# Layer-normalised causal attention with decay, followed by a ternary-weight quantised layer

A Trainium2 kernel in Tile, and a series of changes to it. Each change is traced through the code, then its result is given.

The banded path handles 16 chunks of 512 rows: TensorE forms q, k and v of the next chunk from seven block products each, while scores, exponentials and value sums of the present chunk run in units of four heads. Each pass of the loop over `u` interleaves these products with generators for the normalisation of later rows (`norm`) and for the layers after attention (`rest_a`, `rest_b`). Matmul results other than the scores and value sums pass through three single-slot PSUM tags, which `Banks` hands out by name (`bank(held)`, `bank(one)`, `bank(two)`) or in turn. VectorE and ScalarE read them out to SBUF, and GpSimd prepares block sums and masks there. Tile orders all engines from the accesses and gives a slot to its next tile only after the readers of the earlier one.

## The inputs

The reference program's inputs, by name, type and shape:

~~~text
L0_attn_x: float32 [8, 1024, 512]
L0_attn_Wq: float32 [512, 512]
L0_attn_bq: float32 [512]
L0_attn_Wk: float32 [512, 512]
L0_attn_bk: float32 [512]
L0_attn_Wv: float32 [512, 512]
L0_attn_bv: float32 [512]
L0_attn_Wo: float32 [512, 512]
L0_attn_bo: float32 [512]
L0_ffn_weight: float32 [512, 512]
~~~

## The kernel

This version passes the check below. Parts that the changes do not touch are left out, as marked.

~~~python
import math
from contextlib import ExitStack
import concourse.bass as bass
import concourse.tile as tile
from concourse import mybir
from concourse.masks import make_identity
from concourse._compat import with_exitstack
F32 = mybir.dt.float32
BF16 = mybir.dt.bfloat16
I32 = mybir.dt.int32
AF = mybir.ActivationFunctionType
ALU = mybir.AluOpType
AX = mybir.AxisListType
P = 128
B, T, D = 8, 1024, 512
H, HD = 16, 32
KD = D // P
CT = 512
NCHUNK = T // CT
TPC = CT // P
HPG = P // HD
NG = H // HPG
EPS = 1e-5
SCALE_MIN = 1e-5
QPOS = 7.0
MASKED = -3.0e38
ROUND = 12582912.0
ROOT_HD = math.sqrt(HD)
SLACK = 1.01
BAND_LIMIT = 12.5
NORM, REST = 4, 14
# ... lines 32 to 47 left out
):
    nc = tc.nc
    PSUM = bass.MemoryType.PSUM
    xf = x.rearrange("b t d -> (b t) d")
    of = out.rearrange("b t d -> (b t) d")
    const = ctx.enter_context(tc.tile_pool(name="const", bufs=1))
    ident = const.tile([P, P], F32, name="ident")
    make_identity(nc, ident)
    ident_bf = const.tile([P, P], BF16, name="ident_bf")
    nc.vector.tensor_copy(ident_bf, ident)
    neghalf = const.tile([P, TPC], F32, name="neghalf")
    nc.gpsimd.memset(neghalf, -0.5)
    round_col = const.tile([P, 1], F32, name="round_col")
    nc.gpsimd.memset(round_col, ROUND)
    half1 = const.tile([P, 1], F32, name="half1")
    nc.gpsimd.memset(half1, 0.5)
    ones = const.tile([P, P], F32, name="ones")
    nc.gpsimd.memset(ones, 1.0)
    decay_cols = const.tile([P, 2, 2], F32, name="decay_cols")
# ... lines 67 to 76 left out
    head_rows = const.tile([P, HD], BF16, name="head_rows")
# ... lines 78 to 80 left out
    bq_sb = const.tile([P, KD], F32, name="bq_sb")
    bk_sb = const.tile([P, KD], F32, name="bk_sb")
    bvT_sb = const.tile([P, KD], F32, name="bvT_sb")
    had_sb = const.tile([P, P], F32, name="had_sb")
    had0_sb = const.tile([P, P], F32, name="had0_sb")
    bqk_step = const.tile([P, 2, 2], F32, name="bqk_step")
    bo2 = const.tile([P, D], F32, name="bo2")
    allmax = const.tile([P, 1], F32, name="allmax")
    nc.gpsimd.memset(allmax, 0.0)
    ternT = const.tile([P, KD, D], BF16, name="ternT")
    wscale_row = const.tile([P, D], F32, name="wscale_row")
    def rstd_of(small, var, n, name):
        r = small.tile([P, n], F32, tag=f"rstd{n}", name=name)
# ... lines 94 to 96 left out
    def stats(small, src, name):
        st = small.tile([P, 6], F32, tag="st", name=f"st_{name}")
        mv = small.tile([P, 2], F32, tag="mv", name=f"mv_{name}")
# ... lines 100 to 102 left out
    def norm_in(pools, row0, xnT, t, name):
        xc = pools.row.tile([P, D], F32, tag="xc", name=f"xc_{name}", bufs=2)
# ... lines 105 to 108 left out
        xn = pools.row.tile([P, D], F32, tag="w", name=f"xn_{name}", bufs=1)
        nmr = pools.small.tile([P, 1], F32, tag="nmr", name=f"nmr_{name}")
# ... lines 111 to 114 left out
        pt = pools.ps_m.tile([P, KD, P], F32, tag="pm", name=f"xnT_ps_{name}")
# ... lines 116 to 119 left out
    def project(pools, name, lhs, rhs):
        ps = pools.ps_m.tile([P, D], F32, tag="pm", name=f"{name}_ps")
# ... lines 122 to 124 left out
    def project_qk(pools, which, w, bias_sb, dst, xnT, o, n):
        osl = slice(o * P, (o + 1) * P)
        ps = project(pools, f"{which}_{n}_{o}", lambda k: w[:, k, osl], lambda k: xnT[:, k, :])
        nc.scalar.activation(dst[:, o, :], ps, AF.Identity, bias=bias_sb[:, o : o + 1])
    def project_v(pools, w, v, xnT, t, n):
        tsl = slice(t * P, (t + 1) * P)
        ps = project(pools, f"v_{n}_{t}", lambda k: xnT[:, k, tsl], lambda k: w[:, k, :])
        nc.scalar.copy(v[:, t, :], ps)
    def rest(pools, n, row0, oT, warm=(0, 0, 0), last=False, made=None, homes=("wT", "qi")):
        row, small = pools.row, pools.small
        yield
        xr = row.tile([P, D], F32, tag="u3" if last else "xr", name=f"xr_{n}", bufs=1)
# ... lines 137 to 142 left out
        else:
            y = row.tile([P, D], F32, tag="y", name=f"y_{n}", bufs=2)
# ... lines 145 to 147 left out
        ca = small.tile([P, 1], F32, tag="ca", name=f"ca_{n}")
        nc.gpsimd.tensor_scalar(ca, mva[:, 0:1], ra, -1.0, ALU.mult, ALU.mult)
        yield
        x1 = row.tile([P, D], F32, tag="x1", name=f"x1_{n}", bufs=3)
        nc.vector.scalar_tensor_tensor(x1, y, ra, xr, ALU.mult, ALU.add)
        half = D // 2
        u = row.tile([P, D], F32, tag=homes[0], name=f"u_{n}", bufs=1)
# ... lines 155 to 157 left out
        w = row.tile([P, 2, 2, P], F32, tag="w", name=f"w_{n}", bufs=1)
# ... lines 159 to 161 left out
        pt = pools.ps_m.tile([P, KD, P], F32, tag="pm", name=f"wT_ps_{n}")
# ... lines 163 to 166 left out
        wT = row.tile([P, KD, P], F32, tag=homes[0], name=f"wT_{n}", bufs=1)
        nc.scalar.copy(wT, pt)
        yield
        xh = pools.ps_m.tile([P, D], F32, tag="pm", name=f"h_{n}_ps")
# ... lines 171 to 180 left out
        var = small.tile([P, 1], F32, tag="var", name=f"var_{n}")
# ... lines 182 to 184 left out
        rb = small.tile([P, 1], F32, tag="rstd1", name=f"rstd_b_{n}")
# ... lines 186 to 188 left out
        sc = small.tile([P, 1], F32, tag="sc", name=f"sc_{n}")
# ... lines 190 to 192 left out
        isc = small.tile([P, 1], F32, tag="isc", name=f"isc_{n}")
# ... lines 194 to 196 left out
        qf = row.tile([P, D], F32, tag=homes[0], name=f"qf_{n}", bufs=1)
        nc.scalar.activation(qf, xh, AF.Identity, bias=round_col, scale=isc)
        qi = row.tile([P, D], BF16, tag=homes[1], name=f"qi_{n}", bufs=1)
        nc.vector.tensor_scalar(qi, qf, ROUND, QPOS, ALU.subtract, ALU.min)
        yield
        pq = pools.ps_m.tile([P, KD, P], BF16, tag="pm", name=f"qiT_ps_{n}")
# ... lines 203 to 206 left out
        qiT = row.tile([P, KD, P], BF16, tag=homes[1], name=f"qiT_{n}", bufs=1)
# ... lines 208 to 211 left out
        y2 = row.tile(
# ... lines 213 to 218 left out
        cc = small.tile([P, 1], F32, tag="cc", name=f"cc_{n}")
# ... lines 220 to 240 left out
    class Banks:
        def __init__(self, pool):
            self.pool, self.turn, self.named = pool, 0, None
        def tile(self, shape, dtype, tag, name):
            at, self.named = self.turn if self.named is None else self.named, None
            self.turn = (at + 1) % 3
            return self.pool.tile(shape, dtype, tag=f"{tag}{at}", name=name)
    def band():
        es = ExitStack()
        pools = Pools()
        pools.row = es.enter_context(tc.tile_pool(name="row", bufs=2))
        pools.small = es.enter_context(tc.tile_pool(name="small", bufs=4))
        big = es.enter_context(tc.tile_pool(name="big", bufs=2))
        wts = es.enter_context(tc.tile_pool(name="wts", bufs=1))
        pools.ps_m = Banks(es.enter_context(tc.tile_pool(name="ps_m", bufs=1, space=PSUM)))
        ps_s = es.enter_context(tc.tile_pool(name="ps_s", bufs=1, space=PSUM))
        ps_a = es.enter_context(tc.tile_pool(name="ps_a", bufs=1, space=PSUM))
        small, row = pools.small, pools.row
        class Chunk:
            def __init__(self, at):
                self.at = at
                self.b, self.c = divmod(at, NCHUNK)
                self.n = f"{self.b}_{self.c}"
                self.made = [None, None]
        def norm_tile(ch, t):
            if t == 0:
                ch.xnT = big.tile([P, KD, CT], F32, tag="xnT", name=f"xnT_{ch.n}")
            r0 = ch.b * T + ch.c * CT + t * P
            return norm_in(pools, slice(r0, r0 + P), ch.xnT, t, f"{ch.n}_{t}")
        def norms_of(ch, which, srcs):
            ps = pools.ps_m.tile([P, CT], F32, tag="pm", name=f"n{which}_{ch.n}")
# ... lines 272 to 276 left out
        def largest_of(ch, which, ps):
            m = small.tile([P, 1], F32, tag=f"m{which}", name=f"m{which}_{ch.n}")
            nc.vector.tensor_reduce(m, ps, AX.X, ALU.max)
            return m
        def squares(ch, which, src):
            sq = row.tile([P, KD, CT], BF16, tag="sq", name=f"sq{which}_{ch.n}", bufs=1)
# ... lines 283 to 285 left out
        HB = 2
        HW = HB * P
        class Weight:
            def __init__(self, w, name):
                self.w, self.name = w, name
                self.a11, self.a12 = w[:, :HB, :HW], w[:, HB:, :HW]
                self.a21, self.a22 = w[:, :HB, HW:], w[:, HB:, HW:]
            def combine(self):
                made = []
                for i in (1, 2, 4):
                    made.append(wts.tile([P, HB, HW], F32, name=f"{self.name}_s{i}"))
                s1, s2, s4 = made
                nc.gpsimd.tensor_tensor(s1, self.a21, self.a22, ALU.add)
                nc.gpsimd.tensor_tensor(s2, s1, self.a11, ALU.subtract)
                nc.gpsimd.tensor_tensor(s4, self.a12, s2, ALU.subtract)
                self.parts = {1: self.a11, 2: self.a12, 3: s4, 5: s1, 6: s2}
            def replace(self, engine=nc.gpsimd):
                engine.tensor_tensor(self.a21, self.a11, self.a21, ALU.subtract)
                engine.tensor_scalar(self.a22, self.a22, -1.0, None, ALU.mult)
                self.parts.update({4: self.a22, 7: self.a21})
        class Projections:
            ORDER = (1, 2, 6, 7, 5, 3, 4)
            def __init__(self, ch, before):
                self.ch, self.before, self.done, self.undrained = ch, before, 0, []
                x = ch.xnT
                self.parts = {1: x[:, :HB, :HW], 2: x[:, HB:, :HW], 3: x[:, HB:, HW:]}
                ch.qT = big.tile([P, KD, CT], F32, tag="qT", name=f"qT_{ch.n}")
                ch.kT = big.tile([P, KD, CT], F32, tag="kT", name=f"kT_{ch.n}")
                ch.v = big.tile([P, TPC, D], F32, tag="v", name=f"v_{ch.n}")
            def combine(self, which, engine=nc.gpsimd):
                x = self.ch.xnT
                b11, b12 = x[:, :HB, :HW], x[:, :HB, HW:]
                b21, b22 = x[:, HB:, :HW], x[:, HB:, HW:]
                if which == 0:
                    t = big.tile([P, KD, HB, HW], F32, tag="T", name=f"T_{self.ch.n}", bufs=1)
                    self.t = t
                    engine.tensor_tensor(t[:, 0], b12, b11, ALU.subtract)
                    engine.tensor_tensor(t[:, 1], b22, t[:, 0], ALU.subtract)
                    self.parts.update({5: t[:, 0], 6: t[:, 1]})
                elif which == 1:
                    engine.tensor_tensor(self.t[:, 2], b22, b12, ALU.subtract)
                    self.parts[7] = self.t[:, 2]
                else:
                    engine.tensor_tensor(self.t[:, 3], self.t[:, 1], b21, ALU.subtract)
                    self.parts[4] = self.t[:, 3]
            def product(self):
                kind, at = divmod(self.done, len(self.ORDER))
                self.done += 1
                which = self.ORDER[at]
                name = f"{'qkv'[kind]}{which}_{ch.n}"
                w, x = weights[kind].parts[which], self.parts[which]
                ps = pools.ps_m.tile([P, HB, HW], F32, tag="pm", name=f"{name}_ps")
                for o in range(HB):
                    osl = slice(o * P, (o + 1) * P)
                    for i in range(HB):
                        a, b = (x, w) if kind == 2 else (w, x)
                        nc.tensor.matmul(
                            ps[:, o, :], a[:, i, osl], b[:, i, :], start=(i == 0), stop=(i == HB - 1)
                        )
                self.undrained.append((kind, which, ps, name))
            def drain(self):
                ch = self.ch
                kind, which, ps, name = self.undrained.pop(0)
                dst = (ch.qT, ch.kT, ch.v)[kind]
                lo, hi = slice(0, HB), slice(HB, KD)
                left, right = slice(0, HW), slice(HW, 2 * HW)
                c11, c22 = dst[:, lo, left], dst[:, hi, right]
                c12, c21 = dst[:, lo, right], dst[:, hi, left]
                if kind == 2:
                    c12, c21 = c21, c12
                if which == 1:
                    self.u = row.tile([P, HB, HW], F32, tag="u2", name=f"u2_{name}", bufs=1)
                    if kind == 2:
                        nc.scalar.copy(self.u, ps)
                    else:
                        for o in range(HB):
                            nc.scalar.activation(
                                self.u[:, o, :],
                                ps[:, o, :],
                                AF.Identity,
                                bias=(bq_sb, bk_sb)[kind][:, o : o + 1],
                            )
                elif which == 2:
                    nc.vector.tensor_tensor(c11, ps, self.u, ALU.add)
                elif which == 6:
                    nc.vector.tensor_tensor(self.u, ps, self.u, ALU.add)
                elif which == 7:
                    self.u3 = row.tile([P, HB, HW], F32, tag="u3", name=f"u3_{name}", bufs=1)
                    if kind == 2:
                        nc.vector.tensor_tensor(self.u3, ps, self.u, ALU.add)
                    else:
                        for o in range(HB):
                            nc.vector.scalar_tensor_tensor(
                                self.u3[:, o, :],
                                ps[:, o, :],
                                bqk_step[:, kind, o : o + 1],
                                self.u[:, o, :],
                                ALU.add,
                                ALU.add,
                            )
                elif which == 5:
                    nc.vector.tensor_tensor(c22, ps, self.u3, ALU.add)
                    nc.vector.tensor_tensor(self.u, ps, self.u, ALU.add)
                elif which == 4:
                    nc.vector.tensor_tensor(c21, ps, self.u3, ALU.add)
                else:
                    nc.vector.tensor_tensor(c12, ps, self.u, ALU.add)
            def square(self):
                ch = self.ch
                self.sq = squares(ch, "k", ch.kT) if self.done >= 14 else squares(ch, "q", ch.qT)
            def bound(self):
                self.which = "q" if self.done < 14 else "k"
                self.norms = norms_of(self.ch, self.which, self.sq)
            def largest(self):
                if self.which == "q":
                    self.ch.mq = largest_of(self.ch, "q", self.norms)
                else:
                    self.ch.mk = largest_of(self.ch, "k", self.norms)
                    self.multiply()
            def multiply(self):
                ch, before = self.ch, self.before
                if ch.c:
                    mk = small.tile([P, 1], F32, tag="mkb", name=f"mkb_{ch.n}")
                    nc.vector.tensor_tensor(mk, ch.mk, before.mk, ALU.max)
                    mb = small.tile([P, 1], F32, tag="mb", name=f"mb_{ch.n}")
# ... lines 411 to 415 left out
                m2 = small.tile([P, 1], F32, tag="m2", name=f"m2_{ch.n}")
                nc.vector.tensor_tensor(m2, ch.mq, mk, ALU.mult)
                self.diag = diagonal(m2, ch.n)
            def shift(self, engine=nc.gpsimd):
                ch = self.ch
                shift = small.tile([P, 1], F32, tag="shift", name=f"shift_{ch.n}")
                nc.gpsimd.tensor_tensor(shift, spread_max(self.diag, ch.n), half1, ALU.pow)
                engine.tensor_scalar(shift, shift, -SLACK, -0.5, ALU.mult, ALU.add)
                engine.tensor_scalar(shift, shift, ROUND, None, ALU.add)
                engine.tensor_scalar(shift, shift, ROUND, None, ALU.subtract)
                ch.bias = small.tile([P, 2, 2], F32, tag="bias", name=f"bias_{ch.n}")
                engine.tensor_scalar(ch.bias, decay_cols, shift, None, ALU.add)
        class Output:
            def __init__(self, ch, half):
                x = ch.oT[half]
                self.n = f"{ch.n}_{half}"
                self.b11, self.b12 = x[:, :HB, :P], x[:, :HB, P:]
                self.b21, self.b22 = x[:, HB:, :P], x[:, HB:, P:]
                self.y = [None, None]
                ch.made[half] = self
            def combine(self, which):
                if which == 0:
                    self.t0 = row.tile([P, HB, P], F32, tag="t0", name=f"t0_{self.n}", bufs=1)
                    nc.gpsimd.tensor_tensor(self.t0, self.b12, self.b11, ALU.subtract)
                elif which == 1:
                    self.t1 = row.tile([P, HB, P], F32, tag="t1", name=f"t1_{self.n}", bufs=1)
                    nc.gpsimd.tensor_tensor(self.t1, self.b22, self.t0, ALU.subtract)
                    nc.gpsimd.tensor_tensor(self.b12, self.b22, self.b12, ALU.subtract)
                    self.parts = {
                        1: self.b11, 2: self.b21, 3: self.b22, 5: self.t0, 6: self.t1, 7: self.b12,
                    }
                else:
                    nc.vector.tensor_tensor(self.b21, self.t1, self.b21, ALU.subtract)
                    self.parts[4] = self.b21
            def products(self, *which):
                name = "_".join(map(str, which))
                ps = pools.ps_m.tile([P, 2, HW], F32, tag="pm", name=f"o{name}_{self.n}_ps")
                for at, i in enumerate(which):
                    for k in range(HB):
                        nc.tensor.matmul(
                            ps[:, at, :],
                            self.parts[i][:, k, :],
                            wo.parts[i][:, k, :],
                            start=(k == 0),
                            stop=(k == HB - 1),
                        )
                self.ps = {i: ps[:, at, :] for at, i in enumerate(which)}
            def drain(self, which):
                ps = self.ps[which]
                left, right = slice(0, HW), slice(HW, D)
                add = nc.vector.tensor_tensor
                if which in (2, 5):
                    tt = which // 5
                    self.y[tt] = row.tile(
                        [P, D], F32, tag="y", name=f"y_{self.n}_{tt}", bufs=2
                    )
                if which == 1:
                    self.u = row.tile([P, HW], F32, tag="ou", name=f"ou_{self.n}", bufs=1)
                    add(self.u, ps, bo2[:, left], ALU.add)
                elif which == 2:
                    add(self.y[0][:, left], ps, self.u, ALU.add)
                elif which == 6:
                    add(self.u, ps, self.u, ALU.add)
                    self.u3 = row.tile([P, HW], F32, tag="ou3", name=f"ou3_{self.n}", bufs=1)
                    add(self.u3, self.u, bo2[:, right], ALU.add)
                elif which == 7:
                    add(self.u3, ps, self.u3, ALU.add)
                elif which == 4:
                    add(self.y[0][:, right], ps, self.u3, ALU.add)
                elif which == 5:
                    add(self.y[1][:, right], ps, self.u3, ALU.add)
                    add(self.u, ps, self.u, ALU.add)
                else:
                    add(self.y[1][:, left], ps, self.u, ALU.add)
        def diagonal(col, n):
            diag = row.tile([P, P], F32, tag="diag", name=f"diag_{n}", bufs=1)
            nc.vector.tensor_scalar(diag, ident, col, None, ALU.mult)
            return diag
        def spread_max(diag, n):
            ps = pools.ps_m.tile([P, P], F32, tag="pm", name=f"m_ps_{n}")
            nc.tensor.matmul(ps, ones, diag, start=True, stop=True)
            m = small.tile([P, 1], F32, tag="spread", name=f"spread_{n}")
            nc.vector.tensor_reduce(m, ps, AX.X, ALU.max)
            return m
        class Unit:
            def __init__(self, ch, before, u):
                self.ch, self.before = ch, before
                self.half, self.g = divmod(u, NG)
                self.oT = ch.oT[self.half]
                self.n = f"{ch.n}_{self.half}_{self.g}"
                self.first = ch.c == 0 and self.half == 0
                self.both = None
            def keys(self, which):
                m = 2 * self.half + which
                return (self.before, TPC - 1) if m < 0 else (self.ch, m)
            PARTS = ((0, 0, 2 * P, P), (-1, 0, P, 0), (1, P, P, 3 * P))
            HALF = P // 2
            HALVES = (
                (0, 0, 0, 3), (0, 1, 1, 3), (1, 0, 2, 2), (-1, 1, 0, 2), (-1, 0, 0, 1), (1, 1, 3, 1),
            )
            def parts(self):
                return [p for p in self.PARTS if not (self.first and p[0] < 0)]
            def scores(self):
                ch, g = self.ch, self.g
                q0 = 2 * self.half * P
                hp = self.HALF
                column = {which: sc - qc for which, qc, _, sc in self.PARTS}
                for which, half, first, count in self.HALVES:
                    if self.first and which < 0:
                        continue
                    kc, at = self.keys(which)
                    k0, c0, c1 = at * P + half * hp, first * hp, (first + count) * hp
                    for hh in range(HPG):
                        hsl = slice(hh * HD, (hh + 1) * HD)
                        nc.tensor.matmul(
                            s[half * hp : (half + 1) * hp, hh, column[which] + c0 : column[which] + c1],
                            kc.kT[hsl, g, k0 : k0 + hp],
                            ch.qT[hsl, g, q0 + c0 : q0 + c1],
                            start=True,
                            stop=True,
                            skip_group_check=True,
                        )
                pr = big.tile([P, HPG, 2, 2, P], F32, tag="pr", name=f"pr_{self.n}")
                s5 = s.rearrange("p h (r o c) -> p h r o c", r=2, o=2)
                for own in range(2):
                    r0 = 1 if self.first and not own else 0
                    for h in range(2):
                        cols = slice(h * P // 2, (h + 1) * P // 2)
                        nc.scalar.activation(
                            pr[:, :, r0:, own, cols],
                            s5[:, :, r0:, own, cols],
                            AF.Exp,
                            bias=ch.bias[:, own, h : h + 1],
                        )
                self.pr = pr
            def mask(self):
                own = self.pr[:, :, :, 1, :]
                nc.gpsimd.affine_select(
                    out=own,
                    in_=own,
                    compare_op=ALU.is_ge,
                    fill=0.0,
                    base=0,
                    pattern=[[0, HPG], [0, 2], [1, P]],
                    channel_multiplier=-1,
                )
            def add_keys(self, engine=nc.gpsimd):
                self.both = big.tile([P, HPG, 2, P], F32, tag="both", name=f"both_{self.n}", bufs=1)
                pr, r0 = self.pr, 1 if self.first else 0
                engine.tensor_tensor(
                    self.both[:, :, r0:], pr[:, :, r0:, 0, :], pr[:, :, r0:, 1, :], ALU.add
                )
                if self.first:
                    nc.gpsimd.tensor_copy(self.both[:, :, 0], pr[:, :, 0, 1, :])
            def values(self):
                av = ps_a.tile([P, 2, 2 * P], F32, tag="av", name=f"av_{self.n}")
                pr = self.pr.rearrange("p h r o c -> p h (r o c)")
                parts = self.parts()
                for at_part, (which, qc, w, sc) in enumerate(parts):
                    kc, at = self.keys(which)
                    for hh in range(HPG):
                        h = self.g * HPG + hh
                        nc.tensor.matmul(
                            av[hh * HD : (hh + 1) * HD, 0, qc : qc + w],
                            kc.v[:, at, h * HD : (h + 1) * HD],
                            pr[:, hh, sc : sc + w],
                            start=(at_part == 0),
                            stop=(at_part == len(parts) - 1),
                            skip_group_check=True,
                        )
                of = [None] if self.both else (1, 0)
                for at_part, own in enumerate(of):
                    for hh in range(HPG):
                        nc.tensor.matmul(
                            av[hh * HD : (hh + 1) * HD, 1, :],
                            ones[:, :HD],
                            self.both[:, hh].rearrange("p r c -> p (r c)")
                            if own is None
                            else self.pr[:, hh, :, own],
                            start=(at_part == 0),
                            stop=(at_part == len(of) - 1),
                            skip_group_check=True,
                        )
                self.av = av
            def divide(self):
                av = self.av
                nblk = 2 * P // HD
                st = row.tile([P, nblk, HD], F32, tag="st", name=f"sumT_{self.n}", bufs=1)
                nc.vector.transpose(st.rearrange("p b c -> p (b c)"), av[:, 1, :])
                rc = small.tile([P, nblk], F32, tag="rc", name=f"rc_{self.n}")
                nc.vector.reciprocal(rc, st[:, :, 0])
                rn = row.tile([P, nblk, HD], F32, tag="st", name=f"rn_{self.n}", bufs=1)
                nc.vector.transpose(rn, rc.unsqueeze(2).to_broadcast([P, nblk, HD]))
                nc.vector.tensor_tensor(
                    self.oT[:, self.g, :], av[:, 0, :], rn.rearrange("p b c -> p (b c)"), ALU.mult
                )
        s = ps_s.tile([P, HPG, 4 * P], F32, name="s")
# ... lines 613 to 615 left out
        WARM = {1: (24, 2, 6), 2: (0, 2, 6), 3: (8, 2, 4), 4: (8, 2, 0), 5: (8, 2, 0)}
        LEFT = TPC + 2
# ... lines 618 to 632 left out
        def bank(at):
            pools.ps_m.named = at
        x0 = big.tile([P, TPC, D], F32, tag="pr", name="x0")
# ... lines 636 to 643 left out
        warm = ps_a.tile([P, 2, 2 * P], F32, tag="av", name="warm")
# ... lines 645 to 647 left out
        ch.xnT = big.tile([P, KD, CT], F32, tag="xnT", name=f"xnT_{ch.n}")
        first = Projections(ch, None)
        made = []
        def made_of(t):
            mv = stats(small, x0[:, t, :], f"x0_{t}")
            made.append((mv, rstd_of(small, mv[:, 1:2], 1, f"rstd_x0_{t}")))
        def normalised(t):
            mv, r = made[t]
            xn = row.tile([P, D], F32, tag="x1", name=f"xn_{ch.n}_{t}", bufs=3)
            nc.vector.tensor_scalar(xn, x0[:, t, :], mv[:, 0:1], r, ALU.subtract, ALU.mult)
            made[t] = xn
        def transposed(t):
            pt = pools.ps_m.tile([P, KD, P], F32, tag="pm", name=f"xnT_ps_{ch.n}_{t}")
            for k in range(KD):
                nc.tensor.transpose(pt[:, k, :], made[t][:, k * P : (k + 1) * P], ident)
            nc.scalar.copy(ch.xnT[:, :, t * P : (t + 1) * P], pt)
        def squares_of(dst, blocks, cols):
            nc.scalar.activation(dst[:, blocks, cols], ch.qT[:, blocks, cols], AF.Square)
        made_of(0)
# ... lines 667 to 674 left out
        def go(*which):
            for t in which:
                next(ahead_norms[t])
        for t in range(TPC):
            if t == 0:
                go(0, 1)
            elif t == 1:
                go(0, 2)
            elif t == 3:
                go(1, 3, 2)
            project_v(pools, wv_sb, ch.v, ch.xnT, t, ch.n)
            if t == 0:
                transposed(1)
                normalised(3)
                transposed(2)
                weights[1].combine()
            elif t == 1:
                transposed(3)
                prepare_q(wq_sb)
                weights[1].replace()
                nc.gpsimd.tensor_tensor(bqk_step[:, 0], bq_sb[:, HB:], bq_sb[:, :HB], ALU.subtract)
                nc.gpsimd.tensor_tensor(bqk_step[:, 1], bk_sb[:, HB:], bk_sb[:, :HB], ALU.subtract)
            elif t == 2:
                go(0)
                for kind in range(3):
                    first.combine(kind, nc.vector)
            else:
                weights[0].combine()
                weights[0].replace()
                next(prep)
        kinds = len(Projections.ORDER)
        first.done = kinds
        for i in range(kinds):
            first.product()
            first.drain()
            if i in (0, 2, 4):
                go((1, 2, 3)[i // 2])
            elif i in (1, 3):
                go((2, 3)[i // 2])
            next(prep)
        sqk = squares(ch, "k", ch.kT)
        first.done = 0
        sqq = row.tile([P, KD, CT], BF16, tag="sq", name=f"sqq_{ch.n}", bufs=1)
        for i in range(kinds):
            first.product()
            first.drain()
            if i == 1:
                ch.mk = largest_of(ch, "k", norms_of(ch, "k", sqk))
            elif i == 4:
                squares_of(sqq, slice(0, HB), slice(0, HW))
            elif i == 5:
                squares_of(sqq, slice(0, KD), slice(HW, CT))
            if i == 0:
                next(prep)
        squares_of(sqq, slice(HB, KD), slice(0, HW))
        weights[2].combine()
        weights[2].replace()
        bank(1)
# ... lines 733 to 735 left out
        bank(1)
        ch.mq = largest_of(ch, "q", norms_of(ch, "q", [sqq[:, o, :] for o in range(KD)]))
        first.multiply()
        bank(0)
# ... lines 740 to 742 left out
        bank(1)
        first.shift(nc.vector)
        next(prep)
        def steps(gen, count):
            for _ in range(count):
                if gen is not None:
                    next(gen)
        def ahead(gens):
            held = None
            for g in gens:
                next(g)
                if held:
                    yield held
                held = g
            yield held
            while True:
                yield None
        norms_due = ahead(norm_tile(ch, t) for ch in chunks[2:] for t in range(TPC))
        rests_due = ahead(start_rest(ch, t) for ch in chunks for t in range(TPC))
        held, one, two = 0, 1, 2
        unit = None
        rest_a = rest_b = None
        for at, ch in enumerate(chunks[:-1]):
            before = chunks[at - 1] if ch.c else None
            nxt = chunks[at + 1]
            proj = Projections(nxt, ch if nxt.c else None)
            ch.oT = [
                big.tile([P, NG, 2 * P], F32, tag="oT", name=f"oT_{ch.n}_{half}")
                for half in range(2)
            ]
            for u in range(0, 2 * NG, 2):
# ... lines 774 to 794 left out
                if u >= 4:
                    proj.square()
                if at or u:
                    norm = next(norms_due)
                    steps(norm, 1)
                bank(two)
                proj.product()
                proj.drain()
                rest_b = rest_a
                bank(held)
                steps(rest_b, 1)
                steps(norm, 1)
                if u == 0:
                    if at:
                        proj.combine(0)
                    proj.combine(1)
                rest_a = next(rests_due) if at or u >= 4 else None
                bank(one)
                if out:
                    out.products(1, 2)
                    steps(rest_a, 1)
                    out.drain(1)
                    out.drain(2)
                    bank(held)
                    steps(rest_b, 1)
                    out.combine(2)
                    steps(rest_b, 1)
                    bank(two)
                    out.products(6, 7)
                    out.drain(6)
                    out.drain(7)
                    bank(one)
                    out.products(4, 5)
                    out.drain(4)
                    steps(rest_a, 1)
                    out.drain(5)
                    bank(held)
                    steps(norm, 1)
                    bank(two)
                    out.products(3)
                    out.drain(3)
                else:
                    if not pair:
                        proj.product()
                        proj.drain()
                    steps(rest_a, 1)
                    bank(two)
                    steps(rest_b, 1)
                    steps(rest_a, 1)
                new = Unit(ch, before, u + 1)
                new.scores()
                if u >= 4:
                    bank(held)
                    proj.bound()
                late = at == 0 and u < NG
                if not late:
                    unit.values()
                if u >= 4:
                    held, one, two = one, two, held
                bank(held)
                proj.product()
                if late:
                    unit.values()
                if not out:
                    steps(rest_b, 1)
                if u >= 4:
                    proj.largest()
                new.mask()
                if not out:
                    bank(one)
                    steps(norm, 1)
                steps(rest_a, 1)
                proj.drain()
                new.add_keys()
                steps(rest_b, 1)
                if u < 6:
                    unit.divide()
                bank(two)
                if not pair:
                    proj.product()
                    proj.drain()
                if u == 6:
                    unit.divide()
                unit = new
                if u == 6:
                    bank(held)
                    steps(rest_a, 1)
                    bank(one)
                    proj.product()
                    bank(two)
                    proj.shift()
                    proj.drain()
                    bank(held)
                    proj.product()
                    proj.drain()
                    bank(two)
                    held, two = two, held
                elif pair:
                    steps(rest_a, 1)
                    bank(one)
                    proj.product()
                    proj.drain()
                    bank(two)
                    held, one, two = two, held, one
                else:
                    bank(one)
                    steps(rest_a, 1)
                    bank(held)
                    proj.product()
                    proj.drain()
                    bank(one)
                    held, one, two = one, two, held
                steps(rest_a, 1)
                steps(rest_b, 1)
                steps(rest_a, 2)
                if u == 0:
                    proj.combine(2)
                if not pair and (at, u) < (len(chunks) - 2, 6):
                    Output(ch, u // NG).combine(0)
                if at == 0 and u == 0:
                    wo.combine()
                elif at == 0 and u == 2:
                    wo.replace()
                    nc.gpsimd.tensor_tensor(bo2[:, HW:], bo2[:, HW:], bo2[:, :HW], ALU.subtract)
                elif at == len(chunks) - 2 and u == 4:
                    nc.sync.dma_start(wo_sb, woT.rearrange("(k p) d -> p k d", p=P))
                    nc.gpsimd.tensor_tensor(bo2[:, HW:], bo2[:, HW:], bo2[:, :HW], ALU.add)
        ch, before = chunks[-1], chunks[-2]
        ch.oT = [
            big.tile([P, NG, 2 * P], F32, tag="oT", name=f"oT_{ch.n}_{half}") for half in range(2)
        ]
        new = Unit(ch, before, 0)
        new.scores()
        unit.values()
        unit.divide()
        unit = new
        steps(rest_a, 1)
        new = Unit(ch, before, 1)
        new.scores()
        unit.mask()
        rest_b, rest_a = rest_a, next(rests_due)
        bank(held)
        steps(rest_b, 1)
        bank(one)
        steps(rest_a, 1)
        bank(two)
        steps(rest_b, 1)
        steps(rest_a, 1)
        unit.values()
        steps(rest_b, 1)
        new.mask()
        unit.divide()
        unit = new
        for u in range(2, 2 * NG, 2):
            late, rest_b, rest_a = rest_b, rest_a, next(rests_due)
            steps(rest_b, 1)
            new = Unit(ch, before, u)
            new.scores()
            unit.values()
            unit.divide()
            unit = new
            unit.mask()
            bank(held)
            steps(rest_b, 1)
            bank(one)
            steps(rest_b, 2)
            steps(late, 1)
            steps(rest_b, 1)
            new = Unit(ch, before, u + 1)
            new.scores()
            bank(two)
# ... lines 966 to 996 left out
    def general():
        es = ExitStack()
        pools = Pools()
        pools.row = es.enter_context(tc.tile_pool(name="g_row", bufs=2))
        pools.small = es.enter_context(tc.tile_pool(name="g_small", bufs=4))
        big = es.enter_context(tc.tile_pool(name="g_big", bufs=2))
        pools.ps_m = es.enter_context(tc.tile_pool(name="g_ps_m", bufs=3, space=PSUM))
        ps_s = es.enter_context(tc.tile_pool(name="g_ps_s", bufs=2, space=PSUM))
        ps_a = es.enter_context(tc.tile_pool(name="g_ps_a", bufs=1, space=PSUM))
        small, row = pools.small, pools.row
        gw = es.enter_context(tc.tile_pool(name="g_w", bufs=1))
# ... lines 1008 to 1011 left out
        decay = big.tile([P, T], F32, name="decay", bufs=1)
# ... lines 1013 to 1028 left out
        def attention(ib, qT, kTs, vs):
# ... lines 1030 to 1032 left out
            sums = small.tile([P, H], F32, tag="sums", name=f"g_sums_{ib}")
            av = ps_a.tile([P, NG, P], F32, tag="av", name=f"g_av_{ib}")
            for g in range(NG):
                prs = []
                mx = small.tile([P, HPG], F32, tag="mx", name=f"g_mx_{ib}_{g}")
                for hh in range(HPG):
                    hsl = slice(hh * HD, (hh + 1) * HD)
                    s = ps_s.tile([P, T], F32, tag="s", name=f"g_s_{ib}_{g}_{hh}")
# ... lines 1041 to 1049 left out
                    pr = row.tile([P, T], F32, tag="pr", name=f"g_pr_{ib}_{g}_{hh}", bufs=5)
# ... lines 1051 to 1071 left out
                for jb in range(nb):
                    pt = pools.ps_m.tile([P, HPG, P], F32, tag="pm", name=f"g_pT_ps_{ib}_{g}_{jb}")
                    for hh in range(HPG):
                        nc.tensor.transpose(pt[:, hh, :], prs[hh][:, jb * P : (jb + 1) * P], ident)
                    prT = row.tile([P, HPG, P], F32, tag="prT", name=f"g_prT_{ib}_{g}_{jb}", bufs=3)
# ... lines 1077 to 1087 left out
            rsw = row.tile([P, H, HD], F32, tag="rsw", name=f"g_rsw_{ib}", bufs=1)
            nc.vector.tensor_copy(rsw, sums.unsqueeze(2).to_broadcast([P, H, HD]))
            rp = pools.ps_m.tile([P, NG, P], F32, tag="pm", name=f"g_rp_{ib}")
# ... lines 1091 to 1098 left out
            rn = row.tile([P, NG, P], F32, tag="rn", name=f"g_rn_{ib}", bufs=1)
            nc.scalar.copy(rn, rp)
            oT = row.tile([P, NG, P], F32, tag="oT", name=f"g_oT_{ib}", bufs=2)
            nc.vector.tensor_tensor(oT, av, rn, ALU.mult)
            return oT
        with tc.For_i(0, B, 1) as b:
            kTs, vs = [], []
            for c in range(NCHUNK):
                n = f"g_{c}"
                xnT = big.tile([P, KD, CT], F32, tag="xnT", name=f"xnT_{n}", bufs=1)
# ... lines 1109 to 1112 left out
                qT = big.tile([P, KD, CT], F32, tag="qT", name=f"qT_{n}", bufs=1)
                kT = big.tile([P, KD, CT], F32, tag="kT", name=f"kT_{n}")
                v = big.tile([P, TPC, D], F32, tag="v", name=f"v_{n}")
# ... lines 1116 to 1130 left out
    def load_weight(w, name, dma, pool, tag=None, whole=True):
        s = pool.tile([P, KD, D], F32, name=name, **({"tag": tag} if tag else {}))
# ... lines 1133 to 1138 left out
    wo_sb = const.tile([P, KD, D], F32, name="wo_sb")
# ... lines 1140 to 1156 left out
    def prepare(pools, wf_sb):
        row, w = pools.row, wf_sb
        ws = const.tile([P, KD], F32, name="wscale")
        below = row.tile([P, D], F32, tag="y", name="absolute", bufs=2)
# ... lines 1161 to 1163 left out
        hi = const.tile([P, KD], F32, name="wscale_hi")
        lo = const.tile([P, KD], F32, name="wscale_lo")
        nc.vector.tensor_scalar(hi, ws, 0.5, None, ALU.mult)
        nc.vector.tensor_scalar(lo, ws, -0.5, None, ALU.mult)
        diag = row.tile([P, KD, P], F32, tag="xr", name="wdiag", bufs=1)
        belows, terns = {}, {}
        yield
        def less(k):
            below = row.tile([P, D], F32, tag="y", name=f"below_{k}", bufs=2)
            nc.vector.tensor_scalar(below, w[:, k, :], lo[:, k : k + 1], None, ALU.is_lt)
            belows[k] = below
        def ternary(k):
            tern = row.tile([P, D], BF16, tag=("qi", "st")[k % 2], name=f"tern_{k}", bufs=1)
# ... lines 1177 to 1183 left out
        def transposed(k):
            pt = pools.ps_m.tile([P, KD, P], BF16, tag="pm", name=f"ternT_ps_{k}")
# ... lines 1186 to 1203 left out
        bvw = row.tile([P, D], F32, tag="wT", name="bvw", bufs=1)
        nc.gpsimd.tensor_scalar(bvw, wo_sb[:, 0, :], bvT_sb[:, 0:1], None, ALU.mult)
        for k in range(1, KD):
            more = row.tile([P, D], F32, tag="y2", name=f"bvw_{k}", bufs=2)
# ... lines 1208 to 1214 left out
        pr = pools.ps_m.tile([P, D], F32, tag="pm", name="wscale_ps")
# ... lines 1216 to 1218 left out
        ps = pools.ps_m.tile([P, D], F32, tag="pm", name="bo2_ps")
# ... lines 1220 to 1222 left out
        pt = pools.ps_m.tile([P, 2, KD, P], BF16, tag="pm", name="ternT_ps_2")
# ... lines 1224 to 1232 left out
    ok = const.tile([P, 1], I32, name="ok")
# ... lines 1234 to 1244 left out
def kernel(**inputs):
# ... lines 1246 to 1264 left out
    for name, a in given.items():
        a = np.ascontiguousarray(a)
        arrays[f"in_{name}"] = a
        args.append(
            nc.dram_tensor(f"in_{name}", a.shape, mybir.dt.from_np(a.dtype), kind="ExternalInput").ap()
        )
    args.append(nc.dram_tensor("out_0", (B, T, D), F32, kind="ExternalOutput").ap())
# ... lines 1272 to 1276 left out
~~~

## The check

Each version is built for the chip and then run in the instruction-level simulator with its race detector on. The run must end, and the outputs must be finite and agree with the reference within bounds. A version can fail by a data race (a PSUM bank conflict among them), a semaphore race, a deadlock, NaN or inf, wrong values, a read of memory that it has not written, or a refusal by the build. The simulator fills memory that was never written with NaN and refuses most reads of bytes that still belong to an earlier tile. Tile gives a tile its slot at its first write; tiles of one tag take their slots in the order in which the code first writes them, while other ready work may be reordered; a deadlock over slots is found when the kernel is built.

## Change 1, to the kernel above

This one passes the check and is taken as given; a later change starts from it.

~~~diff
--- before.py
+++ after.py
@@ -899,16 +899,25 @@
                 else:
                     bank(one)
                     steps(rest_a, 1)
-                    bank(held)
+                    bank(two)
                     proj.product()
+                    if u == 6:
+                        bank(held)
+                        proj.shift()
                     proj.drain()
                     bank(one)
-                    held, one, two = one, two, held
+                    if u == 6:
+                        proj.product()
+                        proj.drain()
+                        bank(held)
+                        one, two = two, one
+                    else:
+                        held, one = one, held
                 steps(rest_a, 1)
+                if u == 0:
+                    proj.combine(2)
                 steps(rest_b, 1)
                 steps(rest_a, 2)
-                if u == 0:
-                    proj.combine(2)
                 if not pair and (at, u) < (len(chunks) - 2, 6):
                     Output(ch, u // NG).combine(0)
                 if at == 0 and u == 0:
~~~

## Change 2, to the kernel above

~~~diff
--- before.py
+++ after.py
@@ -723,10 +723,10 @@
             elif i == 4:
                 squares_of(sqq, slice(0, HB), slice(0, HW))
             elif i == 5:
-                squares_of(sqq, slice(0, KD), slice(HW, CT))
+                squares_of(sqq, slice(HB, KD), slice(0, CT))
             if i == 0:
                 next(prep)
-        squares_of(sqq, slice(HB, KD), slice(0, HW))
+        squares_of(sqq, slice(0, HB), slice(HW, CT))
         weights[2].combine()
         weights[2].replace()
         bank(1)
@@ -860,7 +860,7 @@
                 if u >= 4:
                     proj.largest()
                 new.mask()
-                if not out:
+                if not pair:
                     bank(one)
                     steps(norm, 1)
                 steps(rest_a, 1)
~~~

The change splits the late `squares_of` calls by block halves instead of column halves, and makes a norm step in the loop depend on `pair` instead of `out`. Two things are to be checked: whether every `qT` block that `squares_of` reads after the sixth product has been drained by then, and whether each `norm` generator still takes all the steps that fill `xnT`.

In the q loop of the prologue `ORDER` is `(1, 2, 6, 7, 5, 3, 4)`, and each `first.product()` is followed by `first.drain()`. Product 2 writes `c11` at `i == 1`, product 5 writes `c22` at `i == 4`, product 3 writes `c12` at `i == 5`, and product 4 writes `c21` at `i == 6`. Here `c21` is `dst[:, hi, left]`: blocks 2 and 3, columns 0 to 255. The call at `i == 5` is now `squares_of(sqq, slice(HB, KD), slice(0, CT))`, which reads blocks 2 and 3 over all 512 columns, so both `c22` and `c21`. No drain has written `c21` by then. The one that does follows in the code, and Tile makes that write wait for this read, so ScalarE squares a quarter of `ch.qT` that was never written. A chip would square leftover bytes and spoil `ch.mq`.

The norm step is a likely second fault. At `at == 0`, `u == 0` no `Output` exists, and `if not pair:` drops one of the two printed `norm` steps. The prologue stands ahead of that loop, so its read is met first.

Verdict: it reads memory that it has not written, or goes out of bounds.

Result: the version read memory that it had not written, or went out of bounds.

~~~text
RuntimeError: Attempt to read data for sbuf tensor qT_0_0_171 (id: 35) accessed memory that's partially uninitialized
~~~

## Change 3, to the kernel above

~~~diff
--- before.py
+++ after.py
@@ -304,7 +304,7 @@
                 engine.tensor_scalar(self.a22, self.a22, -1.0, None, ALU.mult)
                 self.parts.update({4: self.a22, 7: self.a21})
         class Projections:
-            ORDER = (1, 2, 6, 7, 5, 3, 4)
+            ORDER = (1, 2, 6, 7, 5, 4, 3)
             def __init__(self, ch, before):
                 self.ch, self.before, self.done, self.undrained = ch, before, 0, []
                 x = ch.xnT
@@ -723,10 +723,10 @@
             elif i == 4:
                 squares_of(sqq, slice(0, HB), slice(0, HW))
             elif i == 5:
-                squares_of(sqq, slice(0, KD), slice(HW, CT))
+                squares_of(sqq, slice(HB, KD), slice(0, CT))
             if i == 0:
                 next(prep)
-        squares_of(sqq, slice(HB, KD), slice(0, HW))
+        squares_of(sqq, slice(0, HB), slice(HW, CT))
         weights[2].combine()
         weights[2].replace()
         bank(1)
@@ -840,6 +840,9 @@
                     steps(rest_a, 1)
                     bank(two)
                     steps(rest_b, 1)
+                    if pair:
+                        bank(held)
+                        steps(norm, 1)
                     steps(rest_a, 1)
                 new = Unit(ch, before, u + 1)
                 new.scores()
@@ -860,7 +863,7 @@
                 if u >= 4:
                     proj.largest()
                 new.mask()
-                if not out:
+                if not pair:
                     bank(one)
                     steps(norm, 1)
                 steps(rest_a, 1)
~~~

The change exchanges products 3 and 4 in `ORDER`, splits the late `squares_of` calls by block halves, and moves a norm step in passes that have `pair` but no `out`. Two things are to be checked: whether `parts[4]` and the `qT` blocks that `squares_of` reads are written before use, and whether the moved norm step finds `held` free and leaves `norm` its full step count.

In the prologue all three `first.combine(kind, nc.vector)` calls and the `replace()` of `weights[1]` and `weights[0]` precede the product loops, so `parts[4]` exists on both sides. In the q loop, product 5 writes `c22` at `i == 4`, product 4 writes `c21` at `i == 5`, and product 3 writes `c12` at `i == 6`. The call at `i == 5` reads blocks 2 and 3, that is `c21` and `c22`. The call after the loop reads `c12`. In the unit loop only products 1 and 2 can precede `proj.combine(0)`, and two printed products follow it in pass `u == 0`. `proj.combine(2)` stands near the end of that pass, before the sixth product asks for `parts[4]`.

The pass with `pair` and no `out` is `at == 0`, `u == 0`, where both rests are `None`. It took `norm` steps after `steps(rest_b, 1)` and under `if not out:`. It now takes the first of these and the moved one, again two. `norm_in` has one `ps_m` tile, `pt`. No later printed line steps this generator, so its accesses all precede `bank(held)` and `proj.product()`.

Verdict: it passes the check.

Result: the version passed the check.

## Change 4, on top of change 1

This one passes the check and is taken as given; later changes start from it.

~~~diff
--- before.py
+++ after.py
@@ -472,12 +472,13 @@
                 if which == 1:
                     self.u = row.tile([P, HW], F32, tag="ou", name=f"ou_{self.n}", bufs=1)
                     add(self.u, ps, bo2[:, left], ALU.add)
+                    self.u3 = row.tile([P, HW], F32, tag="ou3", name=f"ou3_{self.n}", bufs=1)
+                    add(self.u3, ps, bo2[:, right], ALU.add)
                 elif which == 2:
                     add(self.y[0][:, left], ps, self.u, ALU.add)
                 elif which == 6:
                     add(self.u, ps, self.u, ALU.add)
-                    self.u3 = row.tile([P, HW], F32, tag="ou3", name=f"ou3_{self.n}", bufs=1)
-                    add(self.u3, self.u, bo2[:, right], ALU.add)
+                    add(self.u3, ps, self.u3, ALU.add)
                 elif which == 7:
                     add(self.u3, ps, self.u3, ALU.add)
                 elif which == 4:
@@ -836,11 +837,10 @@
                 else:
                     if not pair:
                         proj.product()
+                        steps(rest_a, 2)
                         proj.drain()
-                    steps(rest_a, 1)
                     bank(two)
-                    steps(rest_b, 1)
-                    steps(rest_a, 1)
+                    steps(rest_b, 2)
                 new = Unit(ch, before, u + 1)
                 new.scores()
                 if u >= 4:
@@ -849,53 +849,41 @@
                 late = at == 0 and u < NG
                 if not late:
                     unit.values()
-                if u >= 4:
+                if u == 4:
                     held, one, two = one, two, held
+                if not out:
+                    bank(two)
+                    steps(norm, 1)
+                if u == 6:
+                    proj.largest()
                 bank(held)
                 proj.product()
                 if late:
                     unit.values()
-                if not out:
-                    steps(rest_b, 1)
-                if u >= 4:
+                new.mask()
+                steps(rest_a, 1)
+                if u == 4:
                     proj.largest()
-                new.mask()
-                if not out:
-                    bank(one)
-                    steps(norm, 1)
-                steps(rest_a, 1)
+                steps(rest_b, 1)
                 proj.drain()
                 new.add_keys()
-                steps(rest_b, 1)
                 if u < 6:
                     unit.divide()
-                bank(two)
-                if not pair:
+                if pair:
+                    bank(one)
                     proj.product()
                     proj.drain()
                 if u == 6:
                     unit.divide()
                 unit = new
-                if u == 6:
-                    bank(held)
+                if pair:
+                    bank(two)
                     steps(rest_a, 1)
-                    bank(one)
-                    proj.product()
-                    bank(two)
-                    proj.shift()
-                    proj.drain()
                     bank(held)
                     proj.product()
                     proj.drain()
                     bank(two)
                     held, two = two, held
-                elif pair:
-                    steps(rest_a, 1)
-                    bank(one)
-                    proj.product()
-                    proj.drain()
-                    bank(two)
-                    held, one, two = two, held, one
                 else:
                     bank(one)
                     steps(rest_a, 1)
@@ -924,10 +912,8 @@
                     wo.combine()
                 elif at == 0 and u == 2:
                     wo.replace()
-                    nc.gpsimd.tensor_tensor(bo2[:, HW:], bo2[:, HW:], bo2[:, :HW], ALU.subtract)
                 elif at == len(chunks) - 2 and u == 4:
                     nc.sync.dma_start(wo_sb, woT.rearrange("(k p) d -> p k d", p=P))
-                    nc.gpsimd.tensor_tensor(bo2[:, HW:], bo2[:, HW:], bo2[:, :HW], ALU.add)
         ch, before = chunks[-1], chunks[-2]
         ch.oT = [
             big.tile([P, NG, 2 * P], F32, tag="oT", name=f"oT_{ch.n}_{half}") for half in range(2)
~~~

## Change 5, on top of change 4

~~~diff
--- before.py
+++ after.py
@@ -472,13 +472,12 @@
                 if which == 1:
                     self.u = row.tile([P, HW], F32, tag="ou", name=f"ou_{self.n}", bufs=1)
                     add(self.u, ps, bo2[:, left], ALU.add)
-                    self.u3 = row.tile([P, HW], F32, tag="ou3", name=f"ou3_{self.n}", bufs=1)
-                    add(self.u3, ps, bo2[:, right], ALU.add)
                 elif which == 2:
                     add(self.y[0][:, left], ps, self.u, ALU.add)
                 elif which == 6:
                     add(self.u, ps, self.u, ALU.add)
-                    add(self.u3, ps, self.u3, ALU.add)
+                    self.u3 = row.tile([P, HW], F32, tag="ou3", name=f"ou3_{self.n}", bufs=1)
+                    add(self.u3, self.u, bo2[:, right], ALU.add)
                 elif which == 7:
                     add(self.u3, ps, self.u3, ALU.add)
                 elif which == 4:
@@ -864,8 +863,8 @@
                 steps(rest_a, 1)
                 if u == 4:
                     proj.largest()
+                proj.drain()
                 steps(rest_b, 1)
-                proj.drain()
                 new.add_keys()
                 if u < 6:
                     unit.divide()
@@ -912,8 +911,10 @@
                     wo.combine()
                 elif at == 0 and u == 2:
                     wo.replace()
+                    nc.gpsimd.tensor_tensor(bo2[:, HW:], bo2[:, HW:], bo2[:, :HW], ALU.subtract)
                 elif at == len(chunks) - 2 and u == 4:
                     nc.sync.dma_start(wo_sb, woT.rearrange("(k p) d -> p k d", p=P))
+                    nc.gpsimd.tensor_tensor(bo2[:, HW:], bo2[:, HW:], bo2[:, :HW], ALU.add)
         ch, before = chunks[-1], chunks[-2]
         ch.oT = [
             big.tile([P, NG, 2 * P], F32, tag="oT", name=f"oT_{ch.n}_{half}") for half in range(2)
~~~

The change again builds `self.u3` from `self.u` in `drain(6)`, brings back the subtraction and later addition on `bo2`, and drains the product before the `rest_b` step. Two things are to be checked: whether `bo2[:, HW:]` holds the difference for every `Output.drain` and the full bias afterwards, and whether the order of `proj.drain` and the `rest_b` step lets every `ps_m` slot be released.

Write bL and bR for the halves of `bo2`. The subtraction stands at the end of pass `at == 0`, `u == 2`. An `Output` reads `oT` groups 0 and 1 in `combine(0)`, and the unit of group 1 becomes `unit` only after the divides of pass `u == 0`, so the first one is made at the earliest at the end of pass `u == 2` and drained in a later pass. The last is made at `at == 14`, `u == 2`. Its products must precede the reload of `wo_sb` at the end of the next pass, `u == 4`, directly above the addition. Every drain therefore sees bR - bL: `drain(1)` gives `self.u` = p1 + bL, `drain(6)` adds p6, and `self.u3` = p1 + p6 + bR. The addition then restores bR, up to fp32 rounding.

`proj.drain()` takes no `ps_m` tile, so the names and `turn` that the `rest_b` step meets are unchanged. The product in `held` is read one line sooner. The drain itself waits on its matmuls, on `u2` and `u3`, whose earlier tiles are last read by the drains of products 3 and 4, and on the slot of its destination, whose earlier readers stand above it in the code. It needs nothing from the `rest_b` step, so every slot can be released.

Verdict: it passes the check.

Result: the version passed the check.
